# A change to a kernel

A Trainium2 kernel in raw Bass. Each change is traced through the code before it is run; then its result is given, and at the end why.

## The inputs

From the reference program:

~~~python
kernel_name = 'mk_seq_preln_d2_jaxref_r8_a732f0'
~~~

The reference program's inputs, by name, type and shape:

~~~text
L0_attn_resid_pre: float32 [2, 512, 256]
L0_attn_W_Q: float32 [16, 256, 128]
L0_attn_W_K: float32 [16, 256, 128]
L0_attn_W_V: float32 [16, 256, 128]
L0_attn_W_O: float32 [16, 128, 256]
L0_attn_b_Q: float32 [16, 128]
L0_attn_b_K: float32 [16, 128]
L0_attn_b_V: float32 [16, 128]
L0_attn_b_O: float32 [256]
L0_ffn_gate_weight: float32 [16, 256]
L0_ffn_expert_bias: float32 [16]
L0_ffn_gate_proj: float32 [16, 128, 256]
L0_ffn_up_proj: float32 [16, 128, 256]
L0_ffn_down_proj: float32 [16, 256, 128]
L0_ffn_shared_gate: float32 [128, 256]
L0_ffn_shared_up: float32 [128, 256]
L0_ffn_shared_down: float32 [256, 128]
L1_attn_q_w: float32 [256, 256]
L1_attn_k_w: float32 [256, 256]
L1_attn_v_w: float32 [256, 256]
L1_attn_q_b: float32 [256]
L1_attn_k_b: float32 [256]
L1_attn_v_b: float32 [256]
L1_attn_out_w: float32 [256, 256]
L1_attn_out_b: float32 [256]
L1_ffn_gate_w: float32 [16, 256]
L1_ffn_expert_bias: float32 [16]
L1_ffn_w_gate: float32 [16, 128, 256]
L1_ffn_w_up: float32 [16, 128, 256]
L1_ffn_w_down: float32 [16, 256, 128]
L1_ffn_sw_gate: float32 [128, 256]
L1_ffn_sw_up: float32 [128, 256]
L1_ffn_sw_down: float32 [256, 128]
~~~

## The kernel

This version passes the check below. Parts that the changes do not touch are left out, as marked.

~~~python
import itertools
from contextlib import ExitStack
import numpy as np
import concourse.bass as bass
from concourse import mybir
ALU = mybir.AluOpType
ACT = mybir.ActivationFunctionType
AX = mybir.AxisListType
F32 = mybir.dt.float32
F32R = mybir.dt.float32r
BF16 = mybir.dt.bfloat16
P = 128
B, S, D = 2, 512, 256
# ... lines 14 to 22 left out
E, I = 16, 128
# ... lines 24 to 43 left out
def build_program(nc, a, out):
    es = ExitStack()
    with es:
        sems = {}
        def sem(name):
            if name not in sems:
                sems[name] = es.enter_context(nc.semaphore(name))
            return sems[name]
# ... lines 52 to 76 left out
        sin0 = sb("sin0", [P, S])
# ... lines 78 to 85 left out
        q_sw = sb("q_sw", [P, 2, S])
        q_sin = sb("q_sin", [P, 2, S])
        q_rot = sb("q_rot", [P, 2, 2, S])
# ... lines 89 to 161 left out
        bv_rows = sb("bv_rows", [P, H0 * DH0])
# ... lines 163 to 173 left out
        ps = es.enter_context(nc.psum_tensor("ps", [P, 8, BANK], F32))
        cw_dram = [nc.dram_tensor(f"cw_dram{k}", (E, T), F32).ap() for k in range(2)]
        stk_dram = [nc.dram_tensor(f"stk_{t}", (N1 * P, S), F32).ap() for t in ("q", "k")]
        def known(v):
            return isinstance(v, int)
        def wait(eng, name, value):
            if not known(value) or value > 0:
                eng.wait_ge(sem(name), value)
        def valid(n, count):
            return not known(n) or 0 <= n < count
# ... lines 184 to 197 left out
        def ln_xn(dve, k, h):
            dve.wait_ge(sem("ln_rstd"), 2 * k + h + 1)
            for t in range(h * QT, (h + 1) * QT):
                dve.tensor_scalar(xn[:, t, :], x[:, t, :], meanvar[:, t, 0:1], rstd[:, t:t + 1],
                                  ALU.subtract, ALU.mult).then_inc(sem("xn"), 1)
        RING_T = ((2, 0), (2, 1), (3, 0))
        def ln_bank(k, h, c):
            if (k, h) in RING_T:
                return BANK_OF["xT", DC * (2 * k + h) + c]
            return {(0, 0): (4, 7), (0, 1): (0, 1), (1, 0): (5, 6), (1, 1): (0, 1), (3, 1): (2, 3)}[k, h][c]
        def ln_low(dve, k, h):
            for c in range(DC):
                g = DC * h + c
                dve.wait_ge(sem("xT_hi"), 2 * DC * k + g + 1)
                dve.tensor_tensor(xT_lo[:, c, h * S:(h + 1) * S], ps[:, ln_bank(k, h, c), :],
                                  fp(xT_hi[:, c, h * S:(h + 1) * S]), ALU.subtract).then_inc(sem("xT_lo"), 1)
        def ln_pool(pool, k, halves=(0, 1)):
            if k == 0 and 0 in halves:
                pool.memset(minus_half[:, :], -0.5).then_inc(sem("half"), 1)
                pool.wait_ge(sem("half"), 1)
            for h in halves:
                pool.wait_ge(sem("ln_var"), 2 * k + h + 1)
                pool.tensor_tensor(rstd[:, h * QT:(h + 1) * QT], vareps[:, h * QT:(h + 1) * QT], minus_half[:, h * QT:(h + 1) * QT],
                                   ALU.pow).then_inc(sem("ln_rstd"), 1)
        def ln_pe(pe, k, halves=(0, 1)):
            if k == 0:
                pe.wait_ge(sem("ident"), 16)
            for h in halves:
                for c in range(DC):
                    pe.wait_ge(sem("xn"), k * NT + QT * (h + 1))
                    if (k, h) in RING_T:
                        bank_wait(pe, "xT", DC * (2 * k + h) + c)
                    for t in range(QT):
                        last = pe.transpose(ps[:, ln_bank(k, h, c), t * P:(t + 1) * P],
                                            xn[:, h * QT + t, c * P:(c + 1) * P], ident[:, :])
                    last.then_inc(sem("xT_ps"), 1)
        def ln_act(act, k, halves=(0, 1)):
            for half in halves:
                for c in range(DC):
                    act.wait_ge(sem("xT_ps"), 2 * DC * k + DC * half + c + 1)
                    act.activation(xT_hi[:, c, half * S:(half + 1) * S], ps[:, ln_bank(k, half, c), :], ACT.Copy).then_inc(sem("xT_hi"), 1)
        ROW = [slice(S - P * (qi + 1), S) for qi in range(QT)]
        QORDER = (3, 2, 0, 1)
        SPOT = {3: (4, 0), 2: (3, 0), 0: (3, 3 * P), 1: (2, 0)}
        TSPOT = {0: (7, 0), 1: (3, P), 3: (3, 0), 2: (4, 2 * P)}
        TGROUP = ((0,), (1, 3), (2,))
        def of_tile(n, qi):
            return QT * (n - 1) + QORDER.index(qi) + 1
        def of_pair(n, t):
            return 2 * (n - 1) + t + 1
        def of_group(n, g):
            return len(TGROUP) * (n - 1) + g + 1
        def a0_pe(pe, i):
            if valid(i + 2, N0):
                n = i + 2
                b = n // H0 if known(n) else batch[0]
                wait(pe, "wqk_lo", n + 1)
                for t in range(2):
                    wait(pe, "q_rot", of_pair(n, t))
                    for j in range(3 * DC):
                        c, (pw, px) = j // 3, PARTS[j % 3]
                        if known(i) and n == 0 and t == 0 and j % 3 != 1:
                            pe.wait_ge(sem("xT_lo" if px else "xT_hi"), c + 1)
# ... lines 261 to 266 stand in the diff
                for qi in QORDER:
                    wait(pe, "sgn", of_tile(n, qi))
                    if qi == 1:
                        wait(pe, "v0", halves_by(i - 1))
                    bank, col = SPOT[qi]
                    pe.matmul(ps[:, bank, col:col + P * (qi + 1)], q_rot[:, par(1), 0, qi * P:(qi + 1) * P],
                              q_rot[:, par(1), 1, 0:P * (qi + 1)], start=True, stop=True).then_inc(sem("s"), 1)
            if valid(i - 1, N0):
                n = i - 1
                first = known(n) and n % H0 == 0
                wait(pe, "z_lo", n + 1)
                wait(pe, "wo_lo", n + 1)
                if first and n == 0:
                    pe.wait_ge(sem("bv_rows"), 2)
                if first and n > 0:
                    wait(pe, "o_ev", 2)
                for t in range(QT):
                    for j, (pw, pz) in enumerate(PARTS):
                        last = pe.matmul(ps[:, t // 2, t % 2 * D:(t % 2 + 1) * D], z0[pz][:, t * P:(t + 1) * P], wo[pw][:, :],
                                         start=first and t % 2 == 0 and j == 0, stop=j == 2, skip_group_check=True)
                last.then_inc(sem("o"), 1)
            if valid(i, N0):
                n = i
                wait(pe, "w", QT * n + QT)
                wait(pe, "z_lo", n)
                for g, js in enumerate(TGROUP):
                    if g:
                        wait(pe, "sgn", of_tile(min(n + 2, N0) if known(n) else n + 2, (0, 3)[g - 1]))
                    for j in js:
                        bank, col = TSPOT[j]
                        for qi in range(j, QT):
                            kc = (QT - 1 - qi + j) * P
                            last = pe.transpose(ps[:, bank, col + (qi - j) * P:col + (qi - j + 1) * P],
                                                w[:, qi, kc:kc + P], ident[:, :])
                    last.then_inc(sem("wT_ps"), 1)
            if valid(pair_head(i), N0):
# ... lines 303 to 310 stand in the diff
                    t = 2 * odd() + t2
                    for j in range(3 * DC):
                        c, (pw, px) = j // 3, PARTS[j % 3]
                        last = pe.matmul(ps[:, 2, t2 * D:(t2 + 1) * D], (xT_hi, xT_lo)[px][:, c, b * S + t * P:b * S + (t + 1) * P],
                                         wv[pw][:, slot_of(2 - odd()), c, :, :].rearrange("p k d -> p (k d)"),
                                         start=j == 0, stop=j == 3 * DC - 1)
                last.then_inc(sem("v_ps"), 1)
            if known(i) and i == N0 - 1:
                pe.wait_ge(sem("wT_ev"), 3 * i + 2)
                down(pe, 0, 0)
            if valid(i, N0):
                n = i
                wait(pe, "v0", n + 2 - odd())
                wait(pe, "wT_ev", 3 * n + 3)
                for j in range(QT):
                    last = pe.matmul(ps[:, 7, j * P:S], v0[:, slot_of(0), j, odd() * DH0:(odd() + 1) * DH0], wT[:, j, j * P:S],
                                     start=j == 0, stop=j == QT - 1, skip_group_check=True)
                last.then_inc(sem("pv"), 1)
        def a0_act(act, i):
            if valid(i + 2, N0):
                n = i + 2
                for t in range(2):
                    wait(act, "q_ps", of_pair(n + 1, t))
                    wait(act, "q_sin", of_pair(n, t))
                    act.activation(q_in[:, t, :], ps[:, 5 + t, :], ACT.Identity,
                                   bias=bqkv0[:, t, bass.ds(n, 1)]).then_inc(sem("q_ev"), 1)
            if valid(i + 3, N0):
                n = i + 3
                wait(act, "wqk_ld", 16 * (n + 1))
                wait(act, "q_ps", 2 * n)
                act.activation(wqk[0][:, :, :, :], wqk_raw[:, :, :, :], ACT.Copy).then_inc(sem("wqk_hi"), 1)
            if valid(i + 1, N0):
                n = i + 1
                for qi in QORDER:
                    wait(act, "s", of_tile(n + 1, qi))
                    if qi == 2:
                        wait(act, "s", of_tile(n + 1, 0))
                    wait(act, "ex", of_tile(n, qi))
                    bank, col = SPOT[qi]
                    src = ps[:, bank, col:col + P * (qi + 1)]
                    act.activation(sabs[:, qi, ROW[qi]], src, ACT.Abs, scale=SCALE0).then_inc(sem("sabs"), 1)
                    wait(act, "w", of_tile(n - 1, qi))
                    act.activation(sgn[:, par(1), qi, ROW[qi]], src, ACT.Sign).then_inc(sem("sgn"), 1)
            if valid(i, N0):
                n = i
                wait(act, "pv", n)
                for g, js in enumerate(TGROUP):
                    wait(act, "wT_ps", of_group(n + 1, g))
                    for j in js:
                        bank, col = TSPOT[j]
                        last = act.activation(wT[:, j, j * P:S], ps[:, bank, col:col + S - j * P], ACT.Copy)
                    last.then_inc(sem("wT_ev"), 1)
            if valid(i, N0):
                n = i
                wait(act, "wo_ld", 16 * (n + 1))
                wait(act, "o", n)
                act.activation(wo[0][:, :], wo_raw[:, :], ACT.Copy).then_inc(sem("wo_hi"), 1)
            if known(i) and i == H0:
                for k in range(2):
                    act.activation(xn[:, 2 * k:2 * k + 2, :].rearrange("p t d -> p (t d)"), ps[:, k, :], ACT.Copy).then_inc(sem("o_ev"), 1)
            if valid(i + 1, N0):
                n = i + 1
                for qi in QORDER:
                    wait(act, "nmax", of_tile(n + 1, qi))
                    wait(act, "w", of_tile(n, qi))
                    act.activation(ex[:, qi, ROW[qi]], sabs[:, qi, ROW[qi]], ACT.Exp,
                                   bias=nmax[:, qi:qi + 1]).then_inc(sem("ex"), 1)
            if valid(i, N0):
                n = i
                wait(act, "pv", n + 1)
                wait(act, "o", n)
                act.activation(z0[0][:, :], ps[:, 7, :], ACT.Copy).then_inc(sem("z_hi"), 1)
            if not known(i) or i not in (-3, -2):
                wv_high(act, i)
        def wv_high(act, i):
            if valid(i + 4, N0):
                n = i + 4
                wait(act, "wv_ld", 16 * (n + 1))
                wait(act, "v_ps", i + 2 - odd())
                act.activation(wv[0][:, slot_of(4), :, odd(), :], wv_raw[:, :, :], ACT.Copy).then_inc(sem("wv_hi"), 1)
        def v_rows(dve, i):
            if valid(pair_head(i), N0):
                n = pair_head(i)
                col = (n % H0 if known(n) else n - batch[0] * H0) * DH0
                wait(dve, "v_ps", halves_by(i))
                wait(dve, "pv", i - odd())
                if known(i) and i in (-2, 2):
                    dve.wait_ge(sem("bv_rows"), 1 if i < 0 else 2)
                dve.tensor_tensor(v0[:, slot_of(2 - odd()), 2 * odd():2 * odd() + 2, :],
                                  ps[:, 2, :].rearrange("p (t d) -> p t d", t=2),
                                  bv_rows[:, bass.ds(col, 2 * DH0)].unsqueeze(1).broadcast_to([P, 2, 2 * DH0]),
                                  ALU.add).then_inc(sem("v0"), 1)
        def a0_dve(dve, i):
            if valid(i + 2, N0):
                n = i + 2
                for t in range(2):
                    wait(dve, "q_ev", of_pair(n + 1, t))
# ... lines 408 to 413 stand in the diff
                    dve.tensor_tensor(q_rot[:, par(2), t, :], ps[:, 5 + t, :], q_sin[:, t, :], ALU.add).then_inc(sem("q_rot"), 1)
            if valid(i + 1, N0):
                n = i + 1
                wait(dve, "causal", 2 * n + 1)
                for qi in QORDER:
                    dve.tensor_reduce(nmax[:, qi:qi + 1], sabs[:, qi, ROW[qi]], AX.X, ALU.max,
                                      negate=True).then_inc(sem("nmax"), 1)
            if valid(i + 1, N0):
                n = i + 1
                wait(dve, "causal", 2 * n + 2)
                for qi in QORDER:
                    wait(dve, "ex", of_tile(n + 1, qi))
                    dve.scalar_tensor_tensor(out=ex[:, qi, ROW[qi]], in0=sgn[:, par(1), qi, ROW[qi]], scalar=0.0,
                                             in1=ex[:, qi, ROW[qi]], op0=ALU.not_equal, op1=ALU.mult,
                                             accum_out=den[:, qi:qi + 1]).then_inc(sem("den"), 1)
            v_rows(dve, i)
            if valid(i + 1, N0):
                n = i + 1
                wait(dve, "den", 4 * n + 4)
                dve.tensor_scalar(dene[:, :], den[:, :], 1e-6, None, ALU.add).then_inc(sem("dene"), 1)
                wait(dve, "dene", n + 1)
                dve.reciprocal(rden[:, :], dene[:, :]).then_inc(sem("rden"), 1)
            if valid(i, N0):
                n = i
                wait(dve, "z_hi", n + 1)
                dve.tensor_tensor(z0[1][:, :], ps[:, 7, :], fp(z0[0][:, :]), ALU.subtract).then_inc(sem("z_lo"), 1)
            if valid(i + 1, N0):
                n = i + 1
                wait(dve, "rden", n + 1)
                wait(dve, "wT_ps", 3 * n)
                for qi in QORDER:
                    dve.scalar_tensor_tensor(out=w[:, qi, ROW[qi]], in0=ex[:, qi, ROW[qi]], scalar=rden[:, qi:qi + 1],
                                             in1=sgn[:, par(1), qi, ROW[qi]], op0=ALU.mult, op1=ALU.mult).then_inc(sem("w"), 1)
        def wqk_low(pool, i):
            if valid(i + 3, N0):
                n = i + 3
                if known(i) and i == -3:
                    pool.wait_ge(sem("xn"), QT)
# ... lines 452 to 457 stand in the diff
            if known(i) and i == -3:
# ... lines 459 to 468 stand in the diff
                pool.sem_inc(sem("signed"), 1)
                for t in (sabs, sgn[:, par(1)]):
                    diag = t[:, :, S - P:S]
                    pool.affine_select(out=diag, in_=diag, compare_op=ALU.is_ge, fill=0.0, base=0,
                                       pattern=[[0, QT], [-1, P]], channel_multiplier=1).then_inc(sem("causal"), 1)
            if not known(i):
                wqk_low(pool, i)
            if known(i) and N0 - 4 <= i <= N0 - 2:
                ew_low(pool, 0, i - (N0 - 4))
            if valid(i, N0):
                n = i
                wait(pool, "wo_hi", n + 1)
                if not known(i):
                    wait(pool, "den", QT * (n + 2))
                pool.tensor_tensor(wo[1][:, :], wo_raw[:, :], fp(wo[0][:, :]), ALU.subtract).then_inc(sem("wo_lo"), 1)
            if valid(i + 4, N0):
                n = i + 4
                wait(pool, "wv_hi", n + 1)
                if known(i) and i == -4:
                    pool.wait_ge(sem("xn"), QT)
                pool.tensor_tensor(wv[1][:, slot_of(4), :, odd(), :], wv_raw[:, :, :], fp(wv[0][:, slot_of(4), :, odd(), :]),
                                   ALU.subtract).then_inc(sem("wv_lo"), 1)
        def a0_sp(sp, i):
            def head(n):
                return n % H0 if known(n) else n - batch[0] * H0
            def load_wv(sp, n):
                src = a["wv0"][head(n)]
                wait(sp, "wv_lo", n)
                sp.dma_start(wv_raw[:, :, :], src).then_inc(sem("wv_ld"), 16)
            if valid(i + 2, N0):
                n = i + 2
                for t in range(2):
                    wait(sp, "q_ev", of_pair(n + 1, t))
                    for o in range(2):
                        sp.dma_start(q_sw[o:P:2, t, :], q_in[1 - o:P:2, t, :]).then_inc(sem(f"swap{t}"), 16)
            if not known(i):
                load_wv(sp, i + 4)
            if valid(i, N0):
                n = i
                src = a["wo0"][head(n)]
                wait(sp, "wo_lo", n)
                sp.dma_start(wo_raw[:, :], src).then_inc(sem("wo_ld"), 16)
            if valid(i + 4, N0):
                n = i + 4
                src = a["wqk0"][head(n)]
                wait(sp, "wqk_lo", n)
                sp.dma_start(wqk_raw[:, :, :, :], src).then_inc(sem("wqk_ld"), 16)
                if known(i):
                    load_wv(sp, n)
        batch = [0]
        quarter = [0]
        LOOPS0 = {3: (H0 - 6, 0), H0 + 3: (N0 - 6, 1)}
        def par(ahead):
            return (quarter[0] + ahead) % 2
        def odd():
            return quarter[0] % 2
        def slot_of(ahead):
            return (quarter[0] + ahead) // 2 % 2
        def pair_head(i):
            return i + 2 - odd()
        def halves_by(i):
            return i + 3
        def a0_steps(eng, step, at=None, i=-4):
            while i <= N0:
                if i in LOOPS0:
                    last, batch[0] = LOOPS0[i]
                    with eng.Fori((i - 3) // 4, (last - 2) // 4) as r:
                        for k in range(4):
                            quarter[0] = (3 + k) % 4
                            step(eng, 4 * r + 3 + k)
                    i = last + 1
                else:
                    quarter[0] = i % 4
                    step(eng, i)
                    if at:
                        at(eng, i)
                    i += 1
        def a0_at_sp(sp, i):
            if i == H0:
                ffn_sp(sp, 0)
            if i == N0 - 3:
                ew_load(sp, 0, RAW_SLOTS)
        def ones_sp(sp, t, g):
            rows = stk_dram[t].rearrange("(b h r) s -> b h r s", b=B, r=STK)
            sp.wait_ge(sem("ones"), 1)
            for h in range(B):
                sp.dma_start(rows[h, g * H1 // 2:(g + 1) * H1 // 2, ROWS_S:STK, :],
                             fp(ones_r[:, :])).then_inc(sem("ones_st"), 16)
        def a0_at_pool(pool, i):
            if i == -3:
                pool.wait_ge(sem("tab0"), 80)
            if H0 - 5 <= i < H0 - 1:
                t = 2 * (i - (H0 - 5))
                pool.wait_ge(sem("bo_row"), 1)
                pool.wait_ge(sem("xn"), NT)
                pool.tensor_tensor(x[:, t:t + 2, :], x[:, t:t + 2, :],
                                   bo_row[:, 0, :].unsqueeze(1).broadcast_to([P, 2, D]), ALU.add).then_inc(sem("x_bo0"), 1)
            if i in (H0 + 1, H0 + 2):
                k = i - (H0 + 1)
                pool.wait_ge(sem("x_bo0"), 2)
                pool.wait_ge(sem("o_ev"), k + 1)
                pool.tensor_tensor(x[:, 2 * k:2 * k + 2, :], x[:, 2 * k:2 * k + 2, :], xn[:, 2 * k:2 * k + 2, :],
                                   ALU.add).then_inc(sem("x_add"), 1)
            if i == N0 - 4:
                ln_pool(pool, 1, (0,))
                gw_low(pool, 0)
            if i == N0 - 2:
                ew_low(pool, 0, 3)
            if i == N0:
                wait_f(pool, 0, "cw", 1)
                ew_low(pool, 0, 4)
                ln_pool(pool, 1, (1,))
                ew_low(pool, 0, 5)
        def warm(pe, count, bank, src):
            for _ in range(count):
                pe.matmul(ps[:, bank, :], src[:, 0:P], src[:, 0:S], start=True, stop=True)
        def bias_rows(pe, k):
            for h in range(8 * k, 8 * k + 8):
                last = pe.transpose(ps[:, BV_BANK[k] + h % 8 // 4, h % 4 * P:(h % 4 + 1) * P],
                                    bqkv0[:, 2, h:h + 1].broadcast_to([P, P]), ident[:, :])
            last.then_inc(sem("bv_ps"), 1)
        def bias_rows_act(act, k):
            act.wait_ge(sem("bv_ps"), k + 1)
            act.activation(bv_rows[:, 8 * k * DH0:8 * (k + 1) * DH0], ps[:, BV_BANK[k]:BV_BANK[k] + 2, :].rearrange("p b s -> p (b s)"),
                           ACT.Copy).then_inc(sem("bv_rows"), 1)
        def a0_at_pe(pe, i):
            if i == -2:
                ln_pe(pe, 0, (1,))
                pe.wait_ge(sem("tab0"), 80)
                for k in range(2):
                    for c in range(DC):
# ... lines 600 to 605 stand in the diff
                ln_pe(pe, 1, (0,))
            if i == N0 - 2:
                pe.wait_ge(sem("sgn"), of_tile(N0, 1))
                logits(pe, 0, 0)
                gate(pe, 0, 0)
                score_turn(pe, 0, 0)
                up(pe, 0, 0)
            if i == N0 - 1:
                gate(pe, 0, 1)
            if i == N0:
                up(pe, 0, 1)
                gate(pe, 0, 2)
                up(pe, 0, 2)
                cw_turn(pe, 0, 0)
                gate(pe, 0, 3)
                cw_spread(pe, 1)
                up(pe, 0, 3)
                cw_spread(pe, 2)
            if i == -1:
                pe.wait_ge(sem("bo_row"), 1)
                pe.wait_ge(sem("xT_lo"), 2 * DC)
                bias_rows(pe, 1)
        def a0_at_act(act, i):
            if N0 - 5 <= i < N0 and i != N0 - 2:
                ew_high_act(act, 0, i - (N0 - 5))
# ... lines 631 to 639 stand in the diff
                wv_high(act, i)
            if i == -1:
                bias_rows_act(act, 1)
            if i == N0 - 3:
                ln_act(act, 1, (0,))
            if i == N0 - 2:
                score_exp(act, 0, 0)
                silu_of(act, 0, 0)
                ew_high_act(act, 0, 3)
                hid_high(act, 0, 0)
            if i == N0 - 1:
                silu_of(act, 0, 1)
            if i == N0:
                silu_of(act, 0, 2)
                cw_take(act, 0, 0)
                silu_of(act, 0, 3)
                hid_high(act, 0, 1)
                hid_high(act, 0, 2)
                ew_high_act(act, 0, 5)
        def a0_at_dve(dve, i):
            if i == -3:
                ln_stats(dve, 0, 1)
                ln_xn(dve, 0, 1)
                dve.wait_ge(sem("tab0"), 80)
            if i == -2:
                ln_low(dve, 0, 1)
            if i == N0 - 5:
                gw_high(dve, 0)
                ln_stats(dve, 1, 0)
            if i == N0 - 4:
                ln_xn(dve, 1, 0)
            if i == N0 - 3:
                ln_low(dve, 1, 0)
            if i == N0 - 2:
                gated(dve, 0, 0)
                hid_low(dve, 0, 0)
                routes[0] = ffn_route(dve, 0)
                for part in range(2):
                    next(routes[0])
            if i == N0 - 1:
                for part in range(2):
                    next(routes[0])
            if i == N0:
                dve.wait_ge(sem("x_bo0"), 4)
                dve.wait_ge(sem("o"), i)
                for k in range(2):
                    t = QT + 2 * k
                    dve.tensor_tensor(x[:, t:t + 2, :], x[:, t:t + 2, :],
                                      ps[:, k, :].rearrange("p (t d) -> p t d", t=2), ALU.add).then_inc(sem("x_add"), 1)
            if i == N0:
                gated(dve, 0, 1)
                ln_stats(dve, 1, 1)
                gated(dve, 0, 2)
                cw_weighted(dve, 1)
                ln_xn(dve, 1, 1)
                gated(dve, 0, 3)
                cw_weighted(dve, 2)
# ... lines 697 to 703 stand in the diff
        NI = len(ITEMS)
        ROUTED = list(itertools.accumulate(int(m > 0) for m, _ in ITEMS))
        LAG3 = 9
        LOOP_AT = 4
        SPLIT_AHEAD = 2
        CWB_SLOTS = 3
        SPREAD = (3, 0)
        SPREAD_BANK = (1, 0, 1)
        GU_BANKS = ((5, 6), (4, 7))
        GU_LATE = (2, 3)
        SCORET_BANK = {(0, 0): 2, (0, 1): 1, (1, 0): 7, (1, 1): 1}
        Y_BANK = {(0, 0): (2, 3), (0, 1): (0, 1), (1, 0): (4, 7), (1, 1): (0, 1)}
        CWT_BANK = {(0, 0): 0, (0, 1): 1, (1, 0): 7, (1, 1): 3}
        GATE_UP = slice(0, 2 * D)
        DOWN = slice(2 * D, 3 * D)
        T1_AT, LOGIT_AT, ROUTE_AT, CW1_AT = ((4, 10), (5, 11), (9, 12), (14, 16))
        TANH_ITEMS = (4, 5)
        ROUTE_PARTS = (4, 3)
        PAIR_UNTIL = 20
        PER_LAYER = {"gw_ld": 16, "ebias_ld": 32, "gw_hi": 1, "gw_lo": 1, "score_ps": 2, "score_e": 2, "scoreT_ps": 2, "score_rd": 2, "cw": 2, "cwT_ps": 2, "cwT": 2,
                     "cw_st": 32, "ew_lo": NI, "gate": NI, "up": NI, "silu": NI - TANH_ITEMS[0], "gu": NI, "guw": 2 * E,
                     "hid_hi": NI, "hid_lo": NI, "y": NI}
        PER_LAYER |= {f"ew_ld{k}": 16 * len(range(k, NI, RAW_SLOTS)) for k in range(RAW_SLOTS)}
        PER_LAYER |= {f"cwb_ld{k}": 16 * len(range(k + SPREAD[0], 2 * E, CWB_SLOTS)) for k in range(CWB_SLOTS)}
        def wait_f(eng, f, name, value):
            if value > 0:
                eng.wait_ge(sem(name), value + f * PER_LAYER[name])
        def half_of(t, h):
            return t[:, h * S:(h + 1) * S]
        def ready_f(eng, f, i):
            if ITEMS[i][0] > 0:
                wait_f(eng, f, "guw", ROUTED[i])
            else:
                wait_f(eng, f, "gu", i + 1)
        def downs_at(i):
            if i < LAG3:
                return (i - 3,)
            return (i - 3, i - 2) if i == LAG3 else (i - 2,)
        def gu_pair(f, i):
            if f == 0:
                return GU_BANKS[i % 2 if i < PAIR_UNTIL else 0]
            return GU_LATE if i >= M and i % 2 else GU_BANKS[0]
        def gu_before(f, i):
            same = [p for p in range(i) if gu_pair(f, p) == gu_pair(f, i)]
            return same[-1] + 1 if same else 0
        def ew_load(sp, f, i):
            wait_f(sp, f, "ew_lo", i + 1 - RAW_SLOTS)
            sp.dma_start(ew_raw[:, i % RAW_SLOTS, :], a[f"ew{f}"][ITEMS[i][0]]).then_inc(sem(f"ew_ld{i % RAW_SLOTS}"), 16)
        def ffn_sp(sp, f):
            sp.dma_start(gw_raw[:, :, :], a[f"gw{f}"]).then_inc(sem("gw_ld"), 16)
            sp.dma_start(ebias[:, :], a[f"ebias{f}"].partition_broadcast(P)).then_inc(sem("ebias_ld"), 16)
            sp.dma_start(lower4[:, :], a["lower4"].partition_broadcast(P)).then_inc(sem("ebias_ld"), 16)
            for i in range(RAW_SLOTS):
                ew_load(sp, f, i)
        def ffn_sp_run(sp, f):
            def cwb_load(r):
                h, m = divmod(r, E)
                if r >= SPREAD[f] + CWB_SLOTS:
                    wait_f(sp, f, "guw", r + 1 - CWB_SLOTS)
                sp.dma_start(ff[f].cwb[:, r % CWB_SLOTS, :], cw_dram[f][m, h * S:(h + 1) * S].partition_broadcast(P)
                             ).then_inc(sem(f"cwb_ld{r % CWB_SLOTS}"), 16)
            def cw_store(h):
# ... lines 766 to 821 left out
        def cw_weighted(dve, i):
# ... lines 823 to 827 left out
            dve.tensor_tensor(ff[0].guw[:, i % 2, :], ff[0].gu[:, i % 2, :], ps[:, SPREAD_BANK[r], :], ALU.mult).then_inc(sem("guw"), 1)
# ... lines 829 to 914 left out
        def silu_done(eng, f, n):
            if n > TANH_ITEMS[f]:
                wait_f(eng, f, "silu", n - TANH_ITEMS[f])
            elif n > 0:
                eng.wait_ge(sem("gate_half"), TANH_ITEMS[0] * f + n)
        def silu_by_tanh(dve, f, i):
            half = ff[f].gu[:, i % 2, :]
            dve.wait_ge(sem("tanh"), TANH_ITEMS[0] * f + i + 1)
            dve.scalar_tensor_tensor(out=half, in0=half, scalar=1.0, in1=ps[:, gu_pair(f, i)[0], :],
                                     op0=ALU.add, op1=ALU.mult).then_inc(sem("gate_half"), 1)
# ... lines 925 to 933 left out
        def ew_high(eng, f, i):
            wait_f(eng, f, f"ew_ld{i % RAW_SLOTS}", 16 * (i // RAW_SLOTS + 1))
            wait_f(eng, f, "y", i + 1 - EW_SLOTS)
# ... lines 937 to 976 left out
        def weighted(pool, f, i):
# ... lines 978 to 983 left out
            pool.tensor_tensor(ff[f].guw[:, i % 2, :], ff[f].gu[:, i % 2, :], ff[f].cwb[:, r % CWB_SLOTS, :],
                               ALU.mult).then_inc(sem("guw"), 1)
# ... lines 986 to 1001 left out
        def gated(dve, f, i):
# ... lines 1003 to 1010 left out
            if i < TANH_ITEMS[f]:
                dve.scalar_tensor_tensor(out=dst[:, i % 2, :], in0=ff[f].gu[:, i % 2, :], scalar=0.5, in1=ps[:, gu_pair(f, i)[1], :],
                                         op0=ALU.mult, op1=ALU.mult).then_inc(sem("gu"), 1)
            else:
                dve.tensor_tensor(dst[:, i % 2, :], ff[f].gu[:, i % 2, :], ps[:, gu_pair(f, i)[1], :], ALU.mult).then_inc(sem("gu"), 1)
# ... lines 1016 to 1060 left out
        def ffn_route(dve, f):
# ... lines 1062 to 1067 left out
            def ranked(count, n, value, gt, eq, lower, rank):
# ... lines 1069 to 1074 left out
                then(dve.tensor_tensor(eq, eq, lower.unsqueeze(1).broadcast_to([P, count, n * n]), ALU.mult))
# ... lines 1076 to 1082 left out
            for h in range(2):
# ... lines 1084 to 1094 left out
                if f == 0:
# ... lines 1096 to 1106 left out
                    then(dve.tensor_scalar(r.gpen[:, :], r.gkeep[:, :], BIG, -BIG, ALU.mult, ALU.add))
                    msk = r.masked[:, :, :].rearrange("p t (g i) -> p (t g) i", i=GSIZE)
                    over = [P, QT * GROUPS, GSIZE]
                    then(dve.tensor_tensor(msk, grp, r.gkeep[:, :].unsqueeze(2).broadcast_to(over), ALU.mult))
# ... lines 1111 to 1130 left out
                then(dve.scalar_tensor_tensor(out=r.fits[:, :, :], in0=r.fits[:, :, :], scalar=float(TOPK), in1=runs[0][:, :, E:],
                                              op0=ALU.is_le, op1=ALU.mult))
# ... lines 1133 to 1135 left out
                then(dve.tensor_tensor(r.chosen[:, :, :], r.chosen[:, :, :], score, ALU.mult))
# ... lines 1137 to 1143 left out
                dve.scalar_tensor_tensor(out=r.cw[:, h, :, :], in0=r.chosen[:, :, :], scalar=ROUTE_SCALE[f],
                                         in1=r.wrec[:, :].unsqueeze(2).broadcast_to([P, QT, E]),
                                         op0=ALU.mult, op1=ALU.mult).then_inc(sem("cw"), 1)
# ... lines 1147 to 1252 left out
        def bank_wait(eng, kind, n):
            place = ORDER.index((kind, n))
            same = [entry for entry in ORDER[:place] if BANK_OF[entry] == BANK_OF[kind, n]]
            if same:
                kind, n = same[-1]
                eng.wait_ge(sem(DONE_BY[kind]), n + 1 + (2 if kind in ("logits", "scoreT", "cwT") else 0))
# ... lines 1259 to 1555 left out
        def low(eng, g):
            t, mt, h = GROUPS1[g]
            eng.wait_ge(sem("qk1_hi"), g + 1)
            eng.tensor_tensor(qk1[1][:, t, mt, :], rr[:, g % 2, :], fp(qk1[0][:, t, mt, :]),
# ... lines 1560 to 1601 left out
        def group_dve(dve, g, sw):
# ... lines 1603 to 1608 left out
            dve.scalar_tensor_tensor(out=dst[:, g % 2, :], in0=ps[:, BANK_OF["qk", 2 * g + sw], :],
                                     scalar=b1[:, 2 * t + sw, mt:mt + 1], in1=table[:, :],
                                     op0=ALU.add, op1=ALU.mult).then_inc(sem("rs"), 1)
# ... lines 1612 to 1630 left out
        def normal(dve, quad):
# ... lines 1632 to 1636 left out
            dve.tensor_tensor(znT[:, :, quad % 2, :].rearrange("p i (j d) -> p i j d", j=HEADS), zt[:, :, :, 0:DH1],
                              rd[:, :, :].unsqueeze(3).broadcast_to([P, QT, HEADS, DH1]), ALU.mult).then_inc(sem("znT"), 1)
# ... lines 1639 to 1677 left out
                dve.tensor_tensor(x[:, t, :], x[:, t, :], ps[:, bank, 0:D], ALU.add).then_inc(sem("y_add"), 1)
                if t % 2 == 1:
                    dve.wait_ge(sem("y_add"), t + 1)
                    dve.sem_inc(sem("x_add"), 1)
            route = ffn_route(dve, 1)
            routes[1] = route
            for s in range(STEPS):
                for j in range(HEADS):
                    slot_dve(dve, s, j)
                    if (s, j) == (0, 1):
                        ln_stats(dve, 2, 1)
                if s == STEP_T1:
                    ln_low(dve, 2, 1)
                for t in STEP_Y.get(s, ()):
                    if t == 0:
                        dve.wait_ge(sem("x_bo"), 1)
                    y_add(t, BANK_OF["y", t])
                if s == STEP_LN:
                    ln_stats(dve, 3, 0)
                    gw_high(dve, 1)
                if s == STEP_T0:
                    ln_low(dve, 3, 0)
                if STEP_LOGIT < s <= STEP_LOGIT + 2:
                    next(route)
                if s in STEP_ITEM:
                    i = STEP_ITEM[s]
                    gated(dve, 1, i)
                    if i in (1, 3):
                        hid_low(dve, 1, i // 2)
                    if i == 4:
                        hid_low(dve, 1, 2)
                        hid_low(dve, 1, 3)
                if s == STEP_LOGIT + 2:
                    next(route)
        block = es.enter_context(nc.Block())
        @block.sync
        def _(sp):
            for k in range(2):
                sp.dma_start(x[:, 2 * k:2 * k + 2, :], a["x"].rearrange("(t p) d -> p t d", p=P)[:, 2 * k:2 * k + 2, :]
                             ).then_inc(sem(f"x_first{k}"), 16)
            sp.dma_start(ident[:, :], a["ident"]).then_inc(sem("ident"), 16)
            a0_sp(sp, -4)
            sp.dma_start(x[:, QT:NT, :], a["x"].rearrange("(t p) d -> p t d", p=P)[:, QT:NT, :]).then_inc(sem("x_ld"), 16)
            for k in range(2):
                sp.dma_start(bo_in[:, k, :], a[f"bo{k}"]).then_inc(sem("tab0"), 16)
            for dst, name in ((cos0, "cos0"), (sin0, "sin0")):
                sp.dma_start(dst[:, :], a[name]).then_inc(sem("tab0"), 16)
            sp.dma_start(bqkv0[:, :, :], a["bqkv0"]).then_inc(sem("tab0"), 16)
            a0_steps(sp, a0_sp, a0_at_sp, -3)
            ffn_sp_run(sp, 0)
            sp.wait_ge(sem("x_add"), 8)
            a1_sp(sp)
            ffn_sp_run(sp, 1)
            for k in range(4):
                sp.wait_ge(sem("x_add"), 12 + k + 1)
                sp.dma_start(out.rearrange("(t p) d -> p t d", p=P)[:, 2 * k:2 * k + 2, :],
                             x[:, 2 * k:2 * k + 2, :]).then_inc(sem("out"), 16)
            sp.wait_ge(sem("out"), 64)
        @block.tensor
        def _(pe):
            pe.wait_ge(sem("ones"), 1)
            warm(pe, 14, 7, ones_r)
# ... lines 1740 to 1747 stand in the diff
            ffn_pe(pe, 1, LOOP_AT + 1)
        @block.scalar
        def _(act):
            a0_steps(act, a0_act, a0_at_act)
            ffn_act(act, 0, LOOP_AT)
            a1_act(act)
            ffn_act(act, 1, LOOP_AT + 1)
        @block.vector
        def _(dve):
            dve.memset(ones_r[:, :].bitcast(F32), 1.0).then_inc(sem("ones"), 1)
            ln_stats(dve, 0, 0)
            ln_xn(dve, 0, 0)
            ln_low(dve, 0, 0)
            a0_steps(dve, a0_dve, a0_at_dve)
            ffn_dve(dve, 0, routes[0], LOOP_AT)
            a1_dve(dve)
            ffn_dve(dve, 1, routes[1], LOOP_AT + 1)
        @block.gpsimd
        def _(pool):
            ln_pool(pool, 0, (0,))
            a0_steps(pool, a0_pool, a0_at_pool)
            ffn_pool(pool, 0, LOOP_AT)
            a1_pool(pool)
            ffn_pool(pool, 1, LOOP_AT + 1)
def _rope_tables():
    pos = np.arange(S, dtype=np.float32)
    inv0 = (1.0 / np.float32(10000.0) ** (np.arange(0, DH0, 2, dtype=np.float32) / np.float32(DH0))).astype(np.float32)
    f0 = (pos[None, :] * inv0[:, None]).astype(np.float32)
    cos0, sin0 = np.repeat(np.cos(f0), 2, 0), np.repeat(np.sin(f0), 2, 0)
    sin0[0::2] *= -1.0
    inv1 = (1.0 / np.float32(10000.0) ** (np.arange(0, DH1, 2, dtype=np.float32) / np.float32(DH1))).astype(np.float32)
    f1 = (pos[None, :] * inv1[:, None]).astype(np.float32)
    cos1 = np.tile(np.concatenate([np.cos(f1), np.cos(f1)]), (P // DH1, 1))
    sin1 = np.tile(np.concatenate([-np.sin(f1), np.sin(f1)]), (P // DH1, 1))
    return cos0, sin0, cos1, sin1
def _layout(i):
    def chunks(m):
        return m.reshape(-1, P, m.shape[-1]).transpose(1, 0, 2)
    i = {k: np.asarray(v) for k, v in i.items()}
    d = {"x": i["L0_attn_resid_pre"].reshape(T, D), "ident": np.eye(P, dtype=np.float32)}
    d["cos0"], d["sin0"], d["cos1"], d["sin1"] = _rope_tables()
    def heads(wt):
        return wt.reshape(H0, DC, P, DH0).transpose(0, 2, 1, 3)
    d["wqk0"] = np.stack([heads(i["L0_attn_W_Q"]), heads(i["L0_attn_W_K"])], axis=2)
    d["wv0"] = heads(i["L0_attn_W_V"])
    d["wo0"] = i["L0_attn_W_O"].reshape(H0, DH0, D)
    bias = np.stack([i["L0_attn_b_Q"], i["L0_attn_b_K"], i["L0_attn_b_V"]])
    d["bqkv0"] = np.tile(bias.transpose(2, 0, 1), (1, 1, B))
    d["bo0"] = i["L0_attn_b_O"].reshape(DC, P).T
    lower = np.arange(GROUPS)[None, :] < np.arange(GROUPS)[:, None]
    d["lower4"] = lower.astype(np.float32).reshape(-1)
    names = (("gate_weight", "expert_bias", "gate_proj", "up_proj", "down_proj", "shared_gate", "shared_up", "shared_down"),
             ("gate_w", "expert_bias", "w_gate", "w_up", "w_down", "sw_gate", "sw_up", "sw_down"))
    for f in range(2):
        gate_w, ebias, g, u, dn, sg, su, sd = (i[f"L{f}_ffn_{n}"] for n in names[f])
        d[f"gw{f}"] = chunks(gate_w.T)
        d[f"ebias{f}"] = ebias
        every = [(sg, su, sd)] + [(g[e], u[e], dn[e]) for e in range(E)]
        d[f"ew{f}"] = np.stack([np.concatenate([chunks(g_.T).reshape(P, D), chunks(u_.T).reshape(P, D), dn_.T], axis=1)
                                for g_, u_, dn_ in every])
    swap = (np.arange(D) // DH1) * DH1 + (np.arange(D) + DH1 // 2) % DH1
    q, k = i["L1_attn_q_w"], i["L1_attn_k_w"]
    d["w1"] = np.stack([chunks(m.T) for m in (q, q[swap], k, k[swap], i["L1_attn_v_w"], i["L1_attn_out_w"])], axis=1)
    qb, kb = i["L1_attn_q_b"], i["L1_attn_k_b"]
    d["b1"] = np.stack([v.reshape(DC, P).T for v in (qb, qb[swap], kb, kb[swap])], axis=1)
# ... lines 1813 to 1825 left out
~~~

## The check

Each version is built for the chip and then run in the instruction-level simulator with its race detector on. The run must end, and the outputs must be finite and agree with the reference within bounds. A version can fail by a data race, a semaphore race, a deadlock, NaN or inf, wrong values, a read of memory that it has not written, or a refusal by the build. The simulator fills memory that was never written with NaN and refuses most reads of bytes that still belong to an earlier tile. The race detector takes semaphore waits and drains, with what follows from them, as order. Queue order serves between TensorE's matmuls and transposes, except in the row-tile case below; on another engine it does not order a compute instruction's write after an earlier compute instruction's read, whatever the distance. It also counts as data races, when nothing orders them, two engines on one PSUM bank and 32-partition quadrant, reads included; two matmuls from different row tiles of one tiling mode into one bank and quadrant; and two Pool instructions in which different Q7 cores both read or both write the same 16 partitions, the cores being counted from each operand's start partition. A wait on an engine's compute instruction covers its earlier compute instructions. Most reads of SBUF or PSUM bytes last written under another tensor's name are refused, padding included.

## Change 1, to the kernel above

~~~diff
--- before.py
+++ after.py
@@ -261,6 +261,9 @@
                         last = pe.matmul(ps[:, 5 + t, :], wqk[pw][:, t, c, :], (xT_hi, xT_lo)[px][:, c, b * S:(b + 1) * S],
                                          start=j == 0, stop=j == 3 * DC - 1)
                     last.then_inc(sem("q_ps"), 1)
+                if known(i) and n == 0:
+                    pe.wait_ge(sem("tab0"), 80)
+                    bias_rows(pe, 0)
             if valid(i + 1, N0):
                 n = i + 1
                 wait(pe, "q_rot", 2 * n + 2)
@@ -303,8 +306,6 @@
                 n = pair_head(i)
                 b = n // H0 if known(n) else batch[0]
                 wait(pe, "wv_lo", n + 2)
-                if known(i) and n == 0:
-                    pe.wait_ge(sem("bv_rows"), 1)
                 if valid(i + 1, N0):
                     wait(pe, "sgn", of_tile(i + 2, 1))
                 for t2 in range(2):
@@ -408,6 +409,8 @@
                     dve.scalar_tensor_tensor(out=ps[:, 5 + t, :], in0=ps[:, 5 + t, :], scalar=bqkv0[:, t, bass.ds(n, 1)],
                                              in1=cos0[:, :], op0=ALU.add, op1=ALU.mult).then_inc(sem("q_cos"), 1)
                 for t in range(2):
+                    if known(i) and n == 0:
+                        sine(dve, n, t)
                     wait(dve, "q_cos", of_pair(n + 1, t))
                     wait(dve, "q_sin", of_pair(n + 1, t))
                     wait(dve, "s", QT * (n - 1))
@@ -452,6 +455,10 @@
                 wait(pool, "wqk_hi", n + 1)
                 pool.tensor_tensor(wqk[1][:, :, :, :], wqk_raw[:, :, :, :], fp(wqk[0][:, :, :, :]),
                                    ALU.subtract).then_inc(sem("wqk_lo"), 1)
+        def sine(eng, n, t):
+            wait(eng, f"swap{t}", 32 * (n + 1))
+            wait(eng, "q_rot", of_pair(n, t))
+            eng.tensor_tensor(q_sin[:, t, :], q_sw[:, t, :], sin0[:, :], ALU.mult).then_inc(sem("q_sin"), 1)
         def a0_pool(pool, i):
             if known(i):
                 wqk_low(pool, i)
@@ -459,10 +466,9 @@
                 ln_pool(pool, 0, (1,))
             if valid(i + 2, N0):
                 n = i + 2
-                for t in range(2):
-                    wait(pool, f"swap{t}", 32 * (n + 1))
-                    wait(pool, "q_rot", of_pair(n, t))
-                    pool.tensor_tensor(q_sin[:, t, :], q_sw[:, t, :], sin0[:, :], ALU.mult).then_inc(sem("q_sin"), 1)
+                if not known(i) or n > 0:
+                    for t in range(2):
+                        sine(pool, n, t)
             if valid(i + 1, N0):
                 n = i + 1
                 wait(pool, "sgn", QT * n + QT)
@@ -600,6 +606,7 @@
                         last = pe.transpose(ps[:, 7, k * D + c * P:k * D + (c + 1) * P],
                                             bo_in[:, k, c:c + 1].broadcast_to([P, P]), ident[:, :])
                 last.then_inc(sem("bo_ps"), 1)
+                pe.wait_ge(sem("bv_rows"), 1)
                 warm(pe, 7, 3, ones_r)
             if i == N0 - 3:
                 pe.wait_ge(sem("q_rot"), 2 * N0)
@@ -631,9 +638,9 @@
             if i == -3:
                 ln_act(act, 0, (0,))
                 act.wait_ge(sem("tab0"), 80)
-                bias_rows_act(act, 0)
                 wv_high(act, i)
             if i == -2:
+                bias_rows_act(act, 0)
                 ln_act(act, 0, (1,))
                 act.wait_ge(sem("bo_ps"), 1)
                 act.activation(bo_row[:, :, :].rearrange("p k d -> p (k d)"), ps[:, 7, :], ACT.Copy).then_inc(sem("bo_row"), 1)
@@ -697,7 +704,7 @@
                 hid_low(dve, 0, 1)
                 cw_weighted(dve, 3)
                 hid_low(dve, 0, 2)
-        BV_BANK = (2, 0)
+        BV_BANK = (3, 0)
         routes = {}
         M = E + 1
         ITEMS = [(m, h) for h in range(2) for m in range(M)]
@@ -1740,8 +1747,6 @@
             pe.wait_ge(sem("ln_rstd"), 1)
             warm(pe, 5, 7, ones_r)
             ln_pe(pe, 0, (0,))
-            pe.wait_ge(sem("tab0"), 80)
-            bias_rows(pe, 0)
             a0_steps(pe, a0_pe, a0_at_pe)
             ffn_pe(pe, 0, LOOP_AT)
             a1_pe(pe)
~~~

### Trace

1. The hunks, in order.
- Hunk 1 (`a0_pe`, step i = -2, n = 0): after the q/k matmuls into banks 5 and 6, adds a `tab0` wait of 80 and `bias_rows(pe, 0)`; touches `bv_ps`.
- Hunk 2: removes `pe.wait_ge(sem("bv_rows"), 1)` before the first V matmuls into bank 2.
- Hunk 3 (`a0_dve`, n = 0): calls `sine(dve, n, t)`; touches `q_sin`, `q_sw`, `sin0`, `swap{t}`, `q_rot`.
- Hunks 4 and 5: define `sine`; Pool skips it for n = 0.
- Hunk 6 (`a0_at_pe`, i = -2): adds a `bv_rows` wait of 1 before `warm(pe, 7, 3, ones_r)`.
- Hunk 7: moves `bias_rows_act(act, 0)` from i = -3 to the start of i = -2.
- Hunk 8: `BV_BANK` goes from (2, 0) to (3, 0).
- Hunk 9: removes the early `tab0` wait and `bias_rows(pe, 0)` from the TensorE preamble.

2. Banks of `bias_rows(pe, 0)`. `BV_BANK[k] + h % 8 // 4` gives bank 3 for h = 0..3 and bank 4 for h = 4..7, formerly 2 and 3. `bias_rows_act` reads `ps[:, 3:5, :]`, the same two banks. `ln_bank(0, 0, c)` is (4, 7), so bank 4 holds the transposed x of c = 0, read by `ln_act(act, 0, (0,))` and `ln_low(dve, 0, 0)`. Can TensorE overwrite bank 4 while either still reads it? At n = 0, t = 0 the line `pe.wait_ge(sem("xT_lo" if px else "xT_hi"), c + 1)` runs for j % 3 != 1. `PARTS` is left out. The passing matmuls read `xT_lo[:, c, ...]`, and this is the only printed TensorE wait on `xT_lo` before them, so one of j % 3 = 0 or 2 carries px = 1. With DC = 2 (D = 256, P = 128), TensorE has seen `xT_lo` at 1 and 2 before `bias_rows`. `xT_lo` at 1 is the VectorE read of bank 4, which itself waited for `xT_hi` at 1, the ScalarE read. Both readers have finished, so this overwrite is ordered.

3. Next users of banks 3 and 4 against the ScalarE read. In the rest of `a0_pe(-2)`, the blocks for i + 1, i - 1 and i are invalid, and the V block writes bank 2. `ln_pe(pe, 0, (1,))` writes banks (0, 1) and the bo transposes write bank 7. The warm-up writes bank 3 behind the new `bv_rows` wait of 1, which is the completion of the ScalarE copy of banks 3 and 4. The score matmuls at i = -1 use `SPOT` banks 4, 3, 3, 2 and come later on the same queue, behind that wait. Before `bias_rows`, the printed TensorE work touches only banks 7, 4, 5 and 6, so bank 3 has no earlier reader. The ScalarE copy may run beside VectorE work on banks 5 and 6, which are other banks. `ln_low(dve, 0, 1)` reads banks 0 and 1, again disjoint.

4. The removed wait of hunk 2. It kept the V matmuls off bank 2 while ScalarE read the bias there. The bias no longer passes through bank 2, and the V matmuls at i = -2 are now its first printed users. The reader of the `bv_rows` tensor, `v_rows`, keeps `dve.wait_ge(sem("bv_rows"), 1 if i < 0 else 2)` at i = -2. At i = -1, `pair_head(-1)` is -1 + 2 - 1 = 0, col = 0, later on the same queue. Nothing else leaned on the removed line.

5. The removed `tab0` wait of hunk 9. The first TensorE reader of a `tab0` table is `bias_rows` (`bqkv0`), which has the wait directly in front. The five DMAs (two `bo_in`, `cos0`, `sin0`, `bqkv0`) add to 80, the full count. SP issues them before `a0_steps`, so the wait can be met.

6. `sine` on VectorE. It reads `q_sw` after `swap{t}` reaches 32, two DMAs of 16 each. It reads `sin0` after `dve.wait_ge(sem("tab0"), 80)` in `a0_at_dve` at i = -3. The `q_rot` value `of_pair(0, t)` is -1 or 0, so that wait is skipped. All three operands are SBUF fp32 from partition 0, so the Trainium skill's rule on two Vector inputs in different quadrants ("VectorE: DVE Perf Modes") does not bite. That page also warns that a same-engine read after write needs a semaphore: `wait(dve, "q_sin", of_pair(1, t))`, value 1 then 2, follows each `sine` and supplies it before `q_rot` reads `q_sin`.

7. `q_sin` now has two incrementing engines. Can a Pool increment meet a wait meant for VectorE? Counts 1 and 2 come from VectorE. Pool's first `sine` is n = 1, t = 0 at i = -1, waiting `swap0` at 64 and `q_rot` at `of_pair(1, 0)` = 1. The `q_rot` wait alone orders it after VectorE's first increment only. The `swap0` path goes further: SP waits `q_ev` at `of_pair(2, 0)` = 3; ScalarE waits `q_ps` at 3 and `q_sin` at 1. TensorE reaches `q_ps` 3 at i = -1, after `a0_at_pe(-2)`. There `ln_pe(pe, 0, (1,))` waits on `xn`, which VectorE gave at i = -3, so that wait adds nothing. The wait before the n = 1, t = 0 matmuls is `q_rot` at 1, too weak by itself.

8. The remaining links into Pool's first `sine`. TensorE has also passed `bv_rows` at 1 and `wv_lo` at 2. The `bv_rows` copy follows ScalarE's step -2, whose waits (`q_ps` 1, 2, `wqk_ld`) hold no VectorE count past step -3. `wv_lo` at 2 comes from Pool at i = -3 through `wv_high`, again early. ScalarE's queue gives more: before step -1 it runs `ln_act(0, (1,))` and the `bo_ps` wait, both TensorE counts tied to `xn`. Pool's own step -2 waits `wqk_hi` 2 and `wv_hi` 3; the latter waits `wv_ld` and `v_ps` at -2 + 2 - 0 = 0, skipped. The `pe.wait_ge(sem("xT_lo"), 2 * DC)` belongs to `a0_at_pe(-1)`, after the q matmuls of step -1. No printed line puts Pool's increment for (1, 0) after VectorE's increment for (0, 1).

9. Follow that gap. After `q_rot` reaches 1, VectorE issues `sine(dve, 0, 1)` and waits `q_sin` at 2. Meanwhile TensorE can produce `q_ps` 3, ScalarE `q_ev` 3 (needing only `q_sin` at 1), SP `swap0` 64, and Pool then increments `q_sin`. Value 2 can be reached by either increment. The waits at 2 are VectorE's before reading `q_sin[:, 1, :]` and ScalarE's `wait(act, "q_sin", of_pair(1, 1))` before overwriting `q_in[:, 1, :]`. In time VectorE's increment lands far earlier, but no wait orders the two. While Pool made both increments, one engine's order fixed the count.

10. Deadlock. TensorE waits `bv_rows` 1; ScalarE needs `bv_ps` 1, already issued, and its step -2 needs `q_ps` 2 and `wqk_ld` 32. VectorE's `sine` needs swaps that depend on `q_ev` 1 and 2 only. `wv_lo` 2 depends on ScalarE's i = -3 work. No cycle forms.

11. Weighing. The bank moves close (steps 2 to 4), with bank 4 the riskiest and `xT_lo` closing it. The open fault is the `q_sin` count of step 9: two engines' increments, unordered, meet the waits at value 2. Should the detector credit the wrong increment, it would show as a data race on `q_sin`; the semaphore report is expected first.

Verdict before the run: it fails with a semaphore race (chance of passing: 14 in 100).

### Result

The version passed the check. It also gave the right result on a Trainium2 chip.

## Why change 1 passed

A near version failed with a data race:

~~~text
PsumBankConflict: PSUM bank conflict (core 0): PE WRITE(ps) and the earlier Activation READ(ps) both use PSUM bank 3, partitions 0-31, and nothing orders them: the earlier instruction is Activation instruction #9 and engine PE is only synchronized with Activation instructions through #5.
Prior Instruction I-6418 : ACT Activation wait:S[bv_ps]>=1 out=[dt.float32@bv_rows_127_set:[[2048, 128], [1, 1024]]] in=[dt.float32@ps_set+1536:[[4096, 128], [1, 1024]], 0, 1, 0] func=ActivationFunctionType.Copy  update:S[bv_rows]++1
[cut]
~~~

From that version to this one:

~~~diff
--- before.py
+++ after.py
@@ -268,6 +268,4 @@
                 n = i + 1
                 wait(pe, "q_rot", 2 * n + 2)
-                if known(i) and n == 0:
-                    pe.wait_ge(sem("bv_rows"), 1)
                 for qi in QORDER:
                     wait(pe, "sgn", of_tile(n, qi))
@@ -609,4 +607,5 @@
                                             bo_in[:, k, c:c + 1].broadcast_to([P, P]), ident[:, :])
                 last.then_inc(sem("bo_ps"), 1)
+                pe.wait_ge(sem("bv_rows"), 1)
                 warm(pe, 7, 3, ones_r)
             if i == N0 - 3:
~~~

The tightest place is bank 3. With `BV_BANK = (3, 0)`, `bias_rows(pe, 0)` fills banks 3 and 4, and `bias_rows_act(act, 0)` reads them at i = -2. The next TensorE write there is `warm(pe, 7, 3, ones_r)`. The line just before it, `pe.wait_ge(sem("bv_rows"), 1)`, holds it until that copy completes. The score matmuls into banks 4 and 3 follow on the same queue.

The near version kept this wait only before the scores at i = -1, which is after the warm-up. Its message names I-6418, the `bv_rows` copy reading `ps_set+1536` (3 × 512) for 1024 elements, against a TensorE write to bank 3. The TensorE line of the message is cut, but the warm-up is the only printed write to bank 3 between `bias_rows(pe, 0)` and that wait. The deciding rule is in the message: two engines on one bank and quadrant must be ordered. The Trainium skill ("PSUM — Partial Sum Buffer") says such a pair raises a hardware error. The near version on a chip: not run.

The second place is `q_sin`, now incremented by two engines. At i = -1, `a0_pool` begins with `wqk_low`, which waits `wqk_hi` at 3. ScalarE gives that count only after `wait(act, "q_sin", of_pair(n, t))` at 2 and `wait(act, "q_ps", 2 * n)` at 4. Pool's first `sine` therefore follows both VectorE increments.

The trace in hindsight. Step 8 went wrong: "No printed line puts Pool's increment for (1, 0) after VectorE's increment for (0, 1)." It listed Pool's waits at step -2 and assumed that nothing stood before `sine` at step -1.

The diff prints `if known(i): wqk_low(pool, i)` at the head of `a0_pool`. At i = -1, n = 2, so `wait(pool, "wqk_hi", n + 1)` asks for 3. ScalarE's third `wqk_hi` increment comes in its step -1, behind `q_sin` at `of_pair(1, 1)` = 2. It also waits `q_ps` at 4, whose matmuls wait `q_rot` at 2, and VectorE gives that count after `sine(dve, 0, 1)`.

Step 9's "Value 2 can be reached by either increment" is therefore false: Pool is still blocked when the count reaches 2. Step 11 ranked a fault that does not exist and named bank 4 as riskiest, while the near version broke on bank 3. Step 4's "Nothing else leaned on the removed line" overlooks the warm-up into bank 3, which also stood behind that wait and now needs the one that hunk 6 adds. Steps 2 and 3 hold.

To carry over. When the first increments of a counting semaphore move to another engine, list every wait on the original engine's queue up to its first remaining increment, helper calls in the same step included, and follow each back before calling a semaphore race. When a PSUM bank is reassigned, check that the wait on its reader stands before the first later write, warm-up matmuls included.
